# A change to a kernel

A Trainium2 kernel in Tile. Each change is traced through the code before it is run; then its result is given, and at the end why.

## The inputs

From the reference program:

~~~python
kernel_name = 'mk_adj_preln_d2_adj_512_a450c2'
def setup_inputs(seed: int = 0):
    np.random.seed(seed)
    _w = jnp.asarray
    def _rec_inputs():
        import jax
        import jax.numpy as jnp
        _gk = jax.random.key(seed)
        x = -0.0002928 + 1 * jax.random.normal(jax.random.fold_in(_gk, 1), (128, 128, 512), jnp.float32)
        _a = jax.random.bernoulli(jax.random.fold_in(_gk, 2), 0.03125, (128, 128, 128))
        _a = jnp.logical_or(_a, jnp.swapaxes(_a, -1, -2))
        _a = jnp.logical_or(_a, jnp.eye(128, dtype=bool))
        _af = _a.astype(jnp.float32)
        _af = _af * jax.random.uniform(jax.random.fold_in(_gk, 3), (128, 128, 128), jnp.float32, 0.05, 1)
        adj = _af
        _nm = jnp.ones((128, 128), dtype=bool)
        nodemask = jnp.where(_nm, 1.0, 0.0).astype(jnp.float32)
        return x, adj, nodemask
    x, adj, nodemask = _rec_inputs()
    def _L0_gnn_setup():
        import jax, jax.numpy as jnp
        import numpy as np
        B, N, DIN, DOUT, K = (4, 2048, 512, 512, 3)
        key = jax.random.key(seed)
        ks = jax.random.split(key, 8)
        X = jax.random.normal(ks[0], (B, N, DIN), dtype=jnp.float32)
        A = jax.random.uniform(ks[1], (B, N, N), dtype=jnp.float32)
        Wv = jax.random.normal(ks[2], (DIN, DOUT), dtype=jnp.float32) * 0.02
        bv = jax.random.normal(ks[3], (DOUT,), dtype=jnp.float32) * 0.02
        aw = jax.random.normal(ks[4], (2 * DOUT, 1), dtype=jnp.float32) * 0.05
        ab = jax.random.normal(ks[5], (1,), dtype=jnp.float32) * 0.05
        Wk = jax.random.normal(ks[6], (K, DIN, DOUT), dtype=jnp.float32) * 0.02
        bk = jax.random.normal(ks[7], (K, DOUT), dtype=jnp.float32) * 0.02
        return {'X': X, 'A': A, 'Wv': Wv, 'bv': bv, 'aw': aw, 'ab': ab, 'Wk': Wk, 'bk': bk}
    _L0_gnn_all = _L0_gnn_setup()
    _L0_gnn_in = {k: v for k, v in _L0_gnn_all.items() if k in ('Wv', 'bv', 'aw', 'ab', 'Wk', 'bk', )}
    del _L0_gnn_all
    def _L1_gnn_setup():
        import jax, jax.numpy as jnp
        import numpy as np
        B, N, IN_DIM, ATT_DIM = (2, 8192, 512, 512)
        key = jax.random.key(seed)
        k1, k2, k3, k4 = jax.random.split(key, 4)
        X = jax.random.normal(k1, (B, N, IN_DIM), dtype=jnp.float32)
        adj = jax.random.uniform(k2, (B, N, N), dtype=jnp.float32)
        mask = jnp.ones((B, N), dtype=jnp.float32)
        Wqk = jax.random.normal(k3, (IN_DIM, 2 * ATT_DIM), dtype=jnp.float32) / np.sqrt(IN_DIM)
        Wv = jax.random.normal(k4, (IN_DIM, IN_DIM), dtype=jnp.float32) / np.sqrt(IN_DIM)
        return {'X': X, 'adj': adj, 'mask': mask, 'Wqk': Wqk, 'Wv': Wv}
    _L1_gnn_all = _L1_gnn_setup()
    _L1_gnn_in = {k: v for k, v in _L1_gnn_all.items() if k in ('Wqk', 'Wv', )}
    del _L1_gnn_all
    return {
        "x": x,
        "adj": adj,
        "nodemask": nodemask,
        "L0_gnn_Wv": _L0_gnn_in["Wv"],
        "L0_gnn_bv": _L0_gnn_in["bv"],
        "L0_gnn_aw": _L0_gnn_in["aw"],
        "L0_gnn_ab": _L0_gnn_in["ab"],
        "L0_gnn_Wk": _L0_gnn_in["Wk"],
        "L0_gnn_bk": _L0_gnn_in["bk"],
        "L1_gnn_Wqk": _L1_gnn_in["Wqk"],
        "L1_gnn_Wv": _L1_gnn_in["Wv"],
    }
~~~

## The kernel

This version passes the check below. Parts that the changes do not touch are left out, as marked.

~~~python
from contextlib import ExitStack
from functools import partial
import concourse.bass as bass
import concourse.tile as tile
from concourse import mybir
from concourse.masks import make_identity
from concourse._compat import with_exitstack
FP = mybir.dt.float32
AF = mybir.ActivationFunctionType
OP = mybir.AluOpType
AX = mybir.AxisListType
@with_exitstack
def kernel_body(
    ctx: ExitStack,
    tc: tile.TileContext,
    x: bass.AP,
    adj: bass.AP,
    nodemask: bass.AP,
    wv0: bass.AP,
    bv0: bass.AP,
    aw: bass.AP,
    ab: bass.AP,
    wk: bass.AP,
    bk: bass.AP,
    wqk: bass.AP,
    wv1: bass.AP,
    out: bass.AP,
):
    nc = tc.nc
    B, N, D = x.shape
    K = wk.shape[0]
    P = 128
    DC = D // P
    HC = DC // 2
    HD = D // 2
    G = 2
    S32 = 32
    Q = P // S32
    NP = B // G
    EPS = 1e-5
    W2 = HD + 1
    WP = W2 + 3
    assert N == P and B <= P and B % G == 0 and D == 4 * P and K == 3
    NQ = NP // 2
    assert NP % 2 == 0
    const = ctx.enter_context(tc.tile_pool(name="const", bufs=1))
    small = ctx.enter_context(tc.tile_pool(name="small", bufs=3))
    psum = ctx.enter_context(tc.tile_pool(name="psum", bufs=1, space=bass.MemoryType.PSUM))
    dram = ctx.enter_context(tc.tile_pool(name="dram", bufs=3, space=bass.MemoryType.DRAM))
    kept = ctx.enter_context(tc.tile_pool(name="kept", bufs=1))
    layer0 = ExitStack()
    wpool = layer0.enter_context(tc.tile_pool(name="weights0", bufs=1))
    loads = layer0.enter_context(tc.tile_pool(name="loads", bufs=4))
    lefts = layer0.enter_context(tc.tile_pool(name="lefts", bufs=3))
    front = layer0.enter_context(tc.tile_pool(name="front", bufs=2))
    prep_ctx = ExitStack()
    prep = prep_ctx.enter_context(tc.tile_pool(name="prep", bufs=1, side="right"))
    setup_ctx = ExitStack()
    setup = setup_ctx.enter_context(tc.tile_pool(name="setup", bufs=1, side="right"))
    done = {}
    a1, b1, c1, e1, a2, b2, c2, e2 = (psum.tile([P, D], FP, name=n) for n in
                                      ("a1", "b1", "c1", "e1", "a2", "b2", "c2", "e2"))
    set1, set2 = (a1, b1, c1, e1), (a2, b2, c2, e2)
    def behind(what, op, *args, **how):
        with tc.issue_after(done[what]):
            return op(*args, **how)
    def ordered(op, *args, **how):
        with tc.issue_after(done["mm"]):
            done["mm"] = op(*args, **how).ins
    def bcast(ap, offset, n):
        return bass.AP(tensor=ap.tensor, offset=ap.offset + offset, ap=[[0, P], [1, n]])
    xg, ag, agb = {}, {}, {}
    def load_x(p, queue=nc.sync):
        xg[p] = loads.tile([P, G, D], FP, name="xg")
        queue.dma_start(xg[p], x[p * G:(p + 1) * G].rearrange("b n d -> n b d"))
    def load_adj(p):
        s = slice(p * G, (p + 1) * G)
        ag[p] = loads.tile([P, G, N], FP, name="ag", bufs=3)
        nc.sync.dma_start(ag[p], adj[s].rearrange("b n m -> n b m"))
        agb[p] = loads.tile([P, G, Q, S32], FP, name="agb", bufs=2)
        v = adj[s].rearrange("g (q b) (c i) -> c b (g q) i", b=S32, i=S32)
        for c in range(Q):
            nc.gpsimd.dma_start(agb[p][c * S32:(c + 1) * S32].rearrange("p g q i -> p (g q) i"), v[c])
    nc.scalar.preload_act_table_set("natural_log_exp_and_others")
    n2 = DC * 2 * W2
    w2 = kept.tile([P, n2 + 4 * HC * WP], FP, name="w2")
    r2 = w2[:, :n2].rearrange("p (c o) -> p c o", c=DC)
    t2 = w2[:, n2:].rearrange("p (t c o) -> p t c o", t=4, c=HC)[:, :, :, :W2]
    r10 = wpool.tile([P, DC, 2, D], FP, name="r10")
    t10 = wpool.tile([P, 4, HC, D], FP, name="t10")
    rl = prep.tile([P, DC, 2, D], FP, name="rl")
    tl = prep.tile([P, 4, HC, D], FP, name="tl")
    wqk_sb = tl.rearrange("p t c o -> p (t c o)").rearrange("p (c o) -> p c o", c=DC)
    wv0_sb = t10[:, :2].rearrange("p t c o -> p (t c) o")
    wqt = setup.tile([P, DC, Q, DC, S32], FP, name="wqt")
    wkt = setup.tile([P, DC, D], FP, name="wkt")
    aw_bc = setup.tile([P, 2, D], FP, name="aw_bc")
    awj = setup.tile([P, S32], FP, name="awj")
    bkj = setup.tile([P, 2, S32], FP, name="bkj")
    awt = setup.tile([P, S32], FP, name="awt")
    bkt = setup.tile([P, 2, S32], FP, name="bkt")
    nm = setup.tile([B, N], FP, name="nm")
# ... lines 103 to 112 stand in the diff
    nc.gpsimd.dma_start(nm, nodemask)
    nc.gpsimd.dma_start(bkj[:, 0], blocks32(bk, 0, Q, S32))
    nc.gpsimd.dma_start(bkj[:, 1], blocks32(bk, 2 * D, 2 * Q, D // S32))
    ident = const.tile([P, P], FP, name="ident")
    make_identity(nc, ident)
    eps = const.tile([P, 1], FP, name="eps")
    nc.vector.memset(eps, EPS)
    ones = const.tile([P, P], FP, name="ones")
    nc.vector.memset(ones, 1.0)
    bias_a = wpool.tile([P, 2, HD], FP, name="bias_a")
    bias_e = wpool.tile([P, 2, HD], FP, name="bias_e")
    nc.gpsimd.memset(bias_a[:, 0], 0.0)
    nc.gpsimd.memset(bias_e[:, 0], 0.0)
    wcols = [const.tile([P, S32], FP, name=f"wcol{i}") for i in range(3)]
    for t in wcols:
        nc.gpsimd.memset(t, 0.0)
    def rows(dst, w, chunks=range(DC), queue=nc.sync):
        for f in chunks:
# ... lines 131 to 147 stand in the diff
        done["spread"] = nc.tensor.transpose(dst, col.to_broadcast([P, P]), ident).ins
    def combine_steps(r, t):
        def step(i, a, b):
            done["right"] = nc.vector.tensor_sub(t[i], a, b).ins
        return [partial(step, 0, r[0, 1], r[0, 0]), partial(step, 1, r[1, 1], t[0]),
                partial(step, 2, r[1, 1], r[0, 1]), partial(step, 3, r[1, 0], t[1])]
    def combined(r, t):
        return dict(zip((5, 6, 7, 4, 1, 2, 3), t + [r[0, 0], r[1, 0], r[1, 1]]))
    def combine(r, t):
        for step in combine_steps(r, t):
            step()
        return combined(r, t)
    def halves(r, n):
        return {(kh, nh): r[:, kh * HC:(kh + 1) * HC, ..., nh * n:(nh + 1) * n]
                for kh in range(2) for nh in range(2)}
    def pairs(t):
        return [t[:, i].rearrange("p c (k o) -> p c k o", k=2) for i in range(4)]
    cz = const.tile([P, 1], FP, name="cz")
    maskT = const.tile([P, B], FP, name="maskT")
    wscale = const.tile([P, B], FP, name="wscale")
    def warm_whole(bank):
        with tc.issue_after(done["mm"]):
            done["mm"] = nc.tensor.matmul(bank.rearrange("p (k n) -> p k n", n=P), ones,
                                          ones[:, None, :].to_broadcast([P, D // P, P]), start=True, stop=True).ins
    def warm(times, bank, start=True):
        for _ in range(times):
            with tc.issue_after(done["mm"]) if "mm" in done else ExitStack():
                done["mm"] = nc.tensor.matmul(bank[:, :P], ones, ones, start=start, stop=True,
                                              skip_group_check=True).ins
    def over_partitions(dst, col, n):
        return nc.vector.transpose(dst.rearrange("p (j r) -> p j r", r=S32), col[:, :, None].to_broadcast([P, n, S32]))
    def attention_vector_columns():
        done["wk"] = behind("wk", nc.vector.transpose, awt, awj).ins
    def attention_vector(a):
        n = D // S32
        done["wk"] = behind("wk", over_partitions, aw_bc[:, a], awt[:, a * n:(a + 1) * n], n).ins
    def attention_columns():
        ucol = setup.tile([P, 2, DC], FP, name="ucol")
        for f in range(DC):
            for a in range(2):
                junk = front.tile([P, D], FP, name="junk", bufs=1)
                done["u"] = nc.vector.scalar_tensor_tensor(
                    junk, wv0_sb[:, f], 1.0, aw_bc[:, a, :], op0=OP.mult, op1=OP.mult, accum_out=ucol[:, a, f:f + 1]).ins
        for a in range(2):
            at = a * (W2 + HD)
            done["u"] = behind("u", nc.vector.tensor_copy, r2[:, :, at:at + 1], ucol[:, a, :, None]).ins
    ccol = small.tile([P, 2], FP, name="ccol", bufs=1)
    def constant_columns():
        for a in range(2):
            behind("right", nc.vector.scalar_tensor_tensor, awc[:, a], awc[:, a], 1.0, bvc, op0=OP.mult,
                   op1=OP.mult, accum_out=ccol[:, a:a + 1])
        done["right"] = behind("right", nc.vector.tensor_copy, c1[:, D - 1:], ab_bc).ins
    def attention_constant():
        for a in range(2):
            ordered(nc.tensor.matmul, c1[:, D - 1:], ones, ccol[:, a:a + 1], start=False, stop=(a == 1),
                    skip_group_check=True)
        nc.vector.tensor_copy(cz, c1[:, D - 1:])
    def masks():
        ordered(nc.tensor.transpose, c1[:, :B], nm, ident[:B, :B])
        nc.scalar.copy(maskT, c1[:, :B])
        nc.scalar.activation(wscale, maskT, AF.Copy, scale=float(D) ** -0.5)
    def bias_columns():
        n = HD // S32
        v = bkt[:, 0, :2 * n]
        behind("wk", nc.vector.transpose, bkt.rearrange("p s j -> p (s j)"), bkj.rearrange("p s r -> p (s r)"))
        nc.vector.tensor_add(v, v, bkt[:, 0, 2 * n:])
        nc.vector.tensor_add(v, v, bkt[:, 1, :2 * n])
        done["wk"] = nc.vector.tensor_sub(v[:, n:], v[:, n:], v[:, :n]).ins
    def bias():
# ... lines 217 to 242 stand in the diff
            st = small.tile([P, 6], FP, name="st")
            nc.vector.bn_stats(st, src[:, j, :])
            done["aggr"] = nc.vector.bn_aggr(mv[:, j, :], st).ins
        mean, var = mv[:, :, 0], mv[:, :, 1]
        r = small.tile([P, 6, G], FP, name="r")
        behind(gate, nc.scalar.activation, r[:, 0], var, AF.Ln, bias=eps)
        done["ln"] = nc.scalar.activation(r[:, 1], r[:, 0], AF.Exp, scale=-0.5).ins
        if middle:
            middle()
        behind(last if middle else "warm", nc.vector.tensor_mul, r[:, 2], r[:, 1], r[:, 1])
        nc.vector.scalar_tensor_tensor(r[:, 3], var, EPS, r[:, 2], op0=OP.add, op1=OP.mult)
        nc.vector.tensor_scalar(r[:, 4], r[:, 3], -0.5, 1.5, op0=OP.mult, op1=OP.add)
        rs = small.tile([P, 2, G], FP, name="rs")
        nc.vector.tensor_mul(rs[:, 0], r[:, 1], r[:, 4])
        done["rs"] = nc.vector.scalar_tensor_tensor(rs[:, 1], mean, -1.0, rs[:, 0], op0=OP.mult, op1=OP.mult).ins
        return rs
    def norm_relu(src, permuted=False, rs=None):
        rs = statistics(src) if rs is None else rs
        h = front.tile([P, G, D], FP, name="h")
        for j in range(G):
            to, at = h[:, j, :], src[:, j, :]
            if permuted:
                to, at = unpermuted(to), at.rearrange("p (c f a) -> p c f a", c=DC, f=Q)
            done["h"] = nc.scalar.activation(to, at, AF.Relu, bias=rs[:, 1, j:j + 1], scale=rs[:, 0, j:j + 1]).ins
        return h
    def unpermuted(h):
        return h.rearrange("p (f c a) -> p c f a", c=DC, f=Q)
    HV, LEFT, Y2, PZ, T, TT, X1, HV2, FW = ({} for _ in range(9))
    H2D, ATD, X1D = ([dram.tile(shape, FP, name=f"{name}{p}", bufs=1) for p in range(NP)]
                     for name, shape in (("h2d", [G, P, D]), ("atd", [P, G, N]), ("x1d", [G, P, D])))
    FD = [dram.tile([P, 8, G, HC, N], FP, name=f"fd{q}", bufs=1) for q in range(NQ)]
    FACTORS = (1, 5, 2, 6, 3, 7, 4)
    SLOT = {1: 0, 5: 1, 2: 2, 6: 3, 4: 5, 3: 6, 7: 7}
    L21 = 4
    def by_blocks(h, hd=None):
        hd = dram.tile([G, P, D], FP, name="hd") if hd is None else hd
        nc.sync.dma_start(hd.rearrange("g n d -> n g d"), h)
        hv = front.tile([P, G, Q, P], FP, name="hv")
        v = hd.rearrange("g (q b) (c i) -> c b (g q) i", b=S32, i=P)
        for c in range(DC):
            at = hv[c * S32:(c + 1) * S32].rearrange("p g q i -> p (g q) i")
            done["hv"] = nc.sync.dma_start(at, v[c]).ins
        return hv
    def transposed(hv, dst):
        for j in range(G):
            nc.vector.transpose(dst[:, j].rearrange("p f (n b) -> p f n b", n=Q),
                                hv[:, j].rearrange("p n (f a) -> p f n a", f=Q))
    def transposed_by_pe(h, dst, banks):
        for j in range(G):
            pt = banks[j].rearrange("p (f n) -> p f n", f=Q)
            for f in range(Q):
                ordered(nc.tensor.transpose, pt[:, f, :], h[:, j, f * P:(f + 1) * P], ident)
            (nc.vector.tensor_copy if j else nc.scalar.copy)(dst[:, j], pt)
    def left_sums(hT):
        blocks = {(j, kh): hT[:, j, kh * HC:(kh + 1) * HC].rearrange("p c n -> p (c n)")
                  for j in range(G) for kh in range(2)}
        s = lefts.tile([P, 4, HC * N], FP, name="sx")
        nc.vector.tensor_add(s[:, 0], blocks[1, 0], blocks[1, 1])
        nc.vector.tensor_sub(s[:, 1], s[:, 0], blocks[0, 0])
        nc.vector.tensor_sub(s[:, 2], blocks[0, 0], blocks[1, 0])
        done["left"] = nc.vector.tensor_sub(s[:, 3], blocks[0, 1], s[:, 1]).ins
        return dict(zip((5, 6, 7, 3, 1, 2, 4), [s[:, i] for i in range(4)] +
                        [blocks[0, 0], blocks[0, 1], blocks[1, 1]]))
    def strassen(banks, left, right, s, first, ends, steps={}, gate="warm", second="warm", seventh="warm"):
        w = right[1].shape[2:]
        a, b, c, e = (t[:, :w[0]] if len(w) == 1 else t for t in banks)
        def product(bank, i, start=False):
            if len(w) > 1:
                bank = bank.rearrange("p (k o) -> p k o", k=w[0])
            for k in range(HC):
                ordered(nc.tensor.matmul, bank, left[i][:, k * P:(k + 1) * P], right[i][:, k],
                        start=(start and k == 0), stop=(k == HC - 1), skip_group_check=True)
# ... lines 315 to 317 left out
        done["ba"] = behind(second, nc.scalar.copy, b, a).ins
        product(e, 5, first)
        done["s"] = behind(gate, nc.scalar.copy, s[:, 0], e).ins
        product(b, 6)
        done["u2"] = behind("s", nc.scalar.copy, c, b).ins
# ... lines 323 to 325 left out
        done["s7"] = behind(seventh, nc.scalar.copy, s[:, 1], c).ins
# ... lines 327 to 331 left out
    def norm0(p, rs=None):
        h = norm_relu(xg[p], rs=rs)
        HV[p] = by_blocks(h)
    def begin(p):
        hT = lefts.tile([P, G, DC, N], FP, name="x")
        transposed(HV.pop(p), hT)
        LEFT[p] = left_sums(hT)
    def for_layer1(p):
        q, second = divmod(p, 2)
        if p == 0:
            FW[0] = left.tile([P, 8, G, HC, N], FP, name="fw")
        f = FW[0]
        blocks, hv = f[:, L21:SLOT[4] + 1] if second else f[:, 0:SLOT[2] + 1:2], HV2.pop(p)
        for j in range(G):
            for k in range(2):
                done["c12"] = nc.vector.transpose(blocks[:, k, j].rearrange("p f (n b) -> p f n b", n=Q),
                                                  hv[:, j].rearrange("p n (k f a) -> p k f n a", k=2, f=HC)[:, k]).ins
# ... lines 349 to 360 left out
        at = {o: fv[:, i] for o, i in SLOT.items()}
# ... lines 362 to 365 left out
    def y2(p, steps={}, gate=None, after="ln"):
        add = partial(behind, gate, nc.vector.tensor_add) if gate else nc.vector.tensor_add
        y = Y2[p] = front.tile([P, G, 2, WP], FP, name="y2")[:, :, :, :W2]
        s = front.tile([P, 2, WP * 2], FP, name="s", bufs=1)[:, :, :W2]
        def y00(a):
            done["y00"] = behind(after if gate else "warm", nc.scalar.copy, y[:, 0, 0], a).ins
        def y10(c):
            done["y10"] = nc.scalar.copy(y[:, 1, 0], c).ins
        strassen(set2, LEFT[p], right2, s, True, {
# ... lines 375 to 378 left out
        if p > 1:
            t = small.tile([P, G, S32], FP, name="pzt", bufs=1)
            behind(gate or "warm", nc.vector.transpose, t, y[:, :, 0, :S32])
            d = dram.tile([G, Q, S32], FP, name="pzd")
            nc.gpsimd.dma_start(d.rearrange("g q b -> q g b"), t[::S32])
            PZ[p] = front.tile([P, G, N], FP, name="pz")
            done["pzq"] = nc.gpsimd.dma_start(PZ[p].rearrange("p g n -> p (g n)"), bcast(d, 0, G * N)).ins
        else:
            PZ[p] = a2[:, :G * N].rearrange("p (g n) -> p g n", g=G)
# ... lines 388 to 395 left out
    def attention_exp(p, early_work=None, gate="warm"):
        y, pz = Y2[p], PZ.pop(p)
        z = Z[p] = front.tile([P, G, N], FP, name="z", bufs=1)
        for j in range(G):
            done["pz"] = behind(gate, nc.vector.tensor_scalar, z[:, j, :], pz[:, j, :], y[:, j, 1, HD:], cz,
# ... lines 401 to 403 left out
        done["lrelu"] = behind("left" if early_work else "pz", nc.vector.scalar_tensor_tensor, z, z, 0.2, z,
                               op0=OP.mult, op1=OP.max).ins
        done["z"] = behind("warm" if gate == "warm" else "ln", nc.scalar.activation, z, z, AF.Exp).ins
# ... lines 407 to 413 left out
    def attention_t(p, gate="warm"):
        a, z = ag.pop(p), Z.pop(p)
        d = small.tile([P, 2, G], FP, name="d")
        for j in range(G):
            behind(gate, nc.vector.scalar_tensor_tensor, z[:, j, :], z[:, j, :], 1.0, a[:, j, :], op0=OP.mult,
# ... lines 419 to 426 left out
    def t_by_blocks(p):
        t, td = T.pop(p), dram.tile([G, P, N], FP, name="td")
        done["td"] = nc.sync.dma_start(td.rearrange("g n m -> n g m"), t).ins
        tv = front.tile([P, D], FP, name="junk", bufs=1)[:, :G * N].rearrange("p (g q i) -> p g q i", g=G, q=Q)
        TV[p] = tv
        v = td.rearrange("g (q b) (c i) -> c b (g q) i", b=S32, i=S32)
        for c in range(Q):
            done["tv"] = nc.sync.dma_start(tv[c * S32:(c + 1) * S32].rearrange("p g q i -> p (g q) i"), v[c]).ins
# ... lines 435 to 439 left out
    def masked(p, gate):
        aT = MASKED.pop(p)
        for j in range(G):
            b = p * G + j
            behind(gate, nc.scalar.activation, aT[:, j, :], aT[:, j, :], AF.Copy, scale=maskT[:, b:b + 1])
        nc.sync.dma_start(ATD[p], aT)
    def t_transposed(p):
        t, tt = T.pop(p), front.tile([P, G, N], FP, name="tt", bufs=1)
        pt = (a1 if p == NP - 1 else a2)[:, :G * N].rearrange("p (g n) -> p g n", g=G)
        for j in range(G):
            ordered(nc.tensor.transpose, pt[:, j, :], t[:, j, :], ident)
        nc.scalar.copy(tt, pt)
        TT[p] = tt
    def seed_a():
        nc.scalar.copy(a1, bias_a.rearrange("p k o -> p (k o)"))
    def seed_e():
        nc.scalar.copy(e1, bias_e.rearrange("p k o -> p (k o)"))
    def bias_last(bank, bias):
        part = bank[:, HD:]
        nc.vector.tensor_add(part, part, bias[:, 1])
# ... lines 460 to 464 left out
    def y10(p, steps):
        s = front.tile([P, 2, WP * 2], FP, name="s", bufs=1)[:, :, :D]
        def end12(b, t):
            done["c12"] = behind("tt" if 1 < p < NP - 1 else "rs" if p else "t", nc.vector.tensor_add, b, b, t).ins
        def end11(e, t):
            sums = p > 2 and p % 2
            if sums:
                behind("rs" if p < NP - 1 else "t", outer_left_sums)
            done["e"] = behind("sums" if sums else "rs" if p else "t", nc.vector.tensor_add, e, e, t).ins
# ... lines 474 to 478 left out
        strassen(own_set(p), LEFT.pop(p), right10, s, p == NP - 1, {
# ... lines 480 to 482 left out
            (1, 0): lambda c: None}, steps, "warm" if p else "z",
            second="h2" if 1 < p < NP - 1 else "warm")
    def inner(p):
        y = Y2.pop(p)
        z = front.tile([P, G, 2, HD], FP, name="zz", bufs=1)
        for j, nh, bank in blocks1(p):
            ordered(nc.tensor.matmul, bank[:, :HD], TT[p][:, j, :], y[:, j, nh, 1 - nh:W2 - nh], start=False,
                    stop=True, skip_group_check=True)
            nc.scalar.copy(z[:, j, nh], bank[:, :HD])
        return z
    def outer(p, z):
        tt, xs = TT.pop(p), xg.pop(p)
        hb = X1[p] = front.tile([P, G, D], FP, name="x1")
        for j, nh, bank in blocks1(p):
            ordered(nc.tensor.matmul, bank[:, HD:], tt[:, j, :], z[:, j, nh], start=False, stop=True,
                    skip_group_check=True)
        for j, nh, bank in blocks1(p):
            at = slice(nh * HD, (nh + 1) * HD)
            done["x1"] = nc.vector.scalar_tensor_tensor(hb[:, j, at], bank[:, HD:], 0.0, xs[:, j, at],
                                                        OP.max, OP.add).ins
        done["x1d"] = nc.sync.dma_start(X1D[p].rearrange("g n d -> n g d"), hb).ins
    def norm2(p):
        if p not in RS2:
            norm2_statistics(p, "s7")
        rs = RS2.pop(p)
        h = behind("s7", norm_relu, X1[p], rs=rs)
        done["h2"] = done["h"]
        if p < NP - 2:
            HV2[p] = by_blocks(h, H2D[p])
        else:
            nc.sync.dma_start(H2D[p].rearrange("g n d -> n g d"), h)
    RS2 = {}
    def norm2_statistics(p, gate="u2", middle=None):
        RS2[p] = statistics(X1[p], gate, middle)
        done["rs2"] = done["rs"]
    rightl = {}
    RWD = {o: dram.tile([P, 7, HD], FP, name=f"rwd{o}", bufs=1) for o in FACTORS}
    FIRST = 1 + 2 * DC
    LAST = FIRST + 4 * len(FACTORS)
    PIECES = [(o, slice(i, 7 if i == 5 else i + 1)) for o in FACTORS[:4] for i in range(6)]
    OUTER = ({(kh, k): rl[:, kh * HC:(kh + 1) * HC, k] for kh in range(2) for k in range(2)}, [tl[:, i] for i in range(4)])
    STAGED = {}
    def prepare(o, i, stage):
        r = {(k, h): rightl[o][:, k, h * HD:(h + 1) * HD] for k in range(2) for h in range(2)}
        if i == 0:
            STAGED[o] = stage.tile([P, 4, HD], FP, name="stage")
        t = STAGED[o]
        def store():
            behind("pzq", nc.gpsimd.dma_start, RWD[o][:, i], t[:, i])
            if i < 3:
                behind("pzq", nc.gpsimd.dma_start, RWD[o][:, 4 + i], r[((0, 0), (1, 0), (1, 1))[i]])
        return combine_steps(r, [t[:, j] for j in range(4)])[i:i + 1], store
    INNER = {5: 0, 6: 1, 7: 2, 3: 3}
    RIGHT = {5: 0, 6: 1, 7: 2, 4: 3, 1: 4, 2: 5, 3: 6}
    F, IN, H2, AT = {}, {}, {}, {}
    def put(engine, op, *args, **how):
        if engine in done:
            with tc.issue_after(done[engine]):
                done[engine] = op(*args, **how).ins
        else:
            done[engine] = op(*args, **how).ins
    def dve(op, *args, **how):
        put("dve", op, *args, **how)
    def act(op, *args, **how):
        put("act", op, *args, **how)
    def pool(op, *args, **how):
        put("pool", op, *args, **how)
    def sync(*args):
        put("sync", nc.sync.dma_start, *args)
    def swdge(*args, **how):
        put("pool", nc.gpsimd.dma_start, *args, **how)
    def load_left(q, load, halves=(0, 1)):
        if q not in F:
            F[q] = f0 if q % 2 == 0 else back[2].tile([P, 8, G, HC, N], FP, name="f")
        for i in halves:
            half = slice(SLOT[4] if i else 0, 8 if i else L21)
            load(F[q][:, half].rearrange("p o j k n -> p (o j k n)"),
                 FD[q][:, half].rearrange("p o j k n -> p (o j k n)"))
    def inner_sums(q, factors, space=None):
        first, n = min(SLOT[o] for o in factors), len(factors)
        v = F[q][:, first:first + n]
        s = early.tile([P, 4, n, N], FP, name=f"in{first}") if space is None else space.rearrange(
            "p o j k n -> p (o j k n)")[:, :4 * n * N].rearrange("p (i o n) -> p i o n", i=4, o=n)
        b = {(j, k): v[:, :, j, k] for j in range(G) for k in range(2)}
        for o in factors:
            IN[q, o] = s[:, :, SLOT[o] - first]
        return [lambda: dve(nc.vector.tensor_add, s[:, 0], b[1, 0], b[1, 1]),
# ... lines 570 to 604 stand in the diff
    constant_columns()
    with tc.issue_after(done["right"]):
        right10 = combine(halves(r10, HD), pairs(t10))
    with tc.issue_after(done["right"]), tc.issue_after(done["m"]):
        y2(0, {7: attention_constant})
        seed_a()
        seed_e()
        spread_columns(0)
        attention(0)
    with tc.issue_after(done["hv"]):
        load_x(3)
        load_adj(2)
    RS0 = {}
    for p in range(NP):
        weights, weights_end = [], None
        if DC < p <= 2 * DC:
            weights = combine_steps(*OUTER)[p - DC - 1:p - DC]
            weights_end = lambda: rightl.update(combined(*OUTER))
        elif FIRST <= p < LAST:
            o, i = divmod(p - FIRST, 4)
            weights, weights_end = prepare(FACTORS[o], i, stage)
        def between():
            if p == 0:
                RS0[2] = behind("t", statistics, xg[2])
                behind("rs", begin, 1)
                return
            if p + 2 < NP:
                behind("t", begin, p + 2)
            if p + 3 < NP:
                RS0[p + 3] = behind("left", statistics, xg[p + 3],
                                    middle=(lambda: [behind("aggr", step) for step in weights]) if weights else None, last="right")
        if p == NP - 1:
            behind("aggr", attention_t, p)
        def norms():
            at = p + 3 if p else 2
            if at < NP:
                behind("s7", norm0, at, RS0.pop(at))
        steps = {1: between, 3: norms}
        if p in T:
            steps[2] = lambda: t_transposed(p)
        if p > 1:
            steps[5] = lambda: masked(p, "ba")
        if p == NP - 1:
            steps[1] = lambda: bias_last(a2, bias_a)
            steps[5] = lambda: (bias_last(e2, bias_e), masked(p, "ba"))
        y10(p, steps)
        if 0 < p < NP - 1:
            behind("c12", for_layer1, p - 1)
        if LAST < p <= LAST + len(PIECES):
            o, i = PIECES[p - LAST - 1]
            behind("fd", nc.gpsimd.dma_start, RW[o][:, i], RWD[o][:, i])
        if p == NP - 2:
            f0 = w2[:, :8 * G * HC * N].rearrange("p (o j k n) -> p o j k n", o=8, j=G, k=HC)
            for slot in (0, SLOT[4]):
                done["c12"] = behind("c12", nc.vector.tensor_copy, f0[:, slot, 0, 0, :1],
                                     FW[0][:, SLOT[4], 1, 1, N - 1:]).ins
            load_left(0, lambda *args: behind("pzq", nc.gpsimd.dma_start, *args))
            attention_exp(p + 1, gate="c12")
            attention_adj(p + 1)
        if p == NP - 1:
            for step in inner_sums(0, FACTORS[:4]):
                behind("c12", step)
        z = inner(p)
        if p == 0:
            y2(1, {2: lambda: RS0.update({3: behind("left", statistics, xg[3], "u2")})})
# ... lines 670 to 672 left out
        behind("c12" if p else "left", outer, p, z)
        if p + 4 < NP:
            load_x(p + 4)
        if 0 < p <= DC:
            behind("x1d", rows, rl[:, :, 1], wv1, (p - 1,))
        if p == 0:
            setup_ctx.close()
            left = layer0.enter_context(tc.tile_pool(name="left", bufs=1))
            stage_ctx = ExitStack()
            stage = stage_ctx.enter_context(tc.tile_pool(name="stage", bufs=2, side="right"))
        if p + 2 < NP:
            def ahead():
                attention_exp(p + 1, gate="aggr")
# ... lines 686 to 699 left out
        if p == LAST:
# ... lines 701 to 703 left out
            RW = {o: early.tile([P, 7, HD], FP, name=f"rw{o}") for o in FACTORS[:4]}
# ... lines 705 to 711 left out
    back = [ctx.enter_context(tc.tile_pool(name=f"back{i}", bufs=1)) for i in range(4)]
    def begin_quad(q):
        S[q] = [back[0].tile([P, 2, D], FP, name=f"s{i}") for i in (1, 2)]
        C[q] = back[3 if q % 3 else 0].tile([P, 4, G, 2, HD], FP, name="c", bufs=2 if q % 3 else 1)
        W[q] = wcols[q % 3]
    def load_rest(q, load):
        H2[q] = back[2 + q % 2].tile([P, 2, G, D], FP, name="h2")
        AT[q] = back[3 * (q % 2)].tile([P, 2, G, N], FP, name="at")
# ... lines 720 to 725 left out
    for o in FACTORS[4:]:
        RW[o] = back[1].tile([P, 7, HD], FP, name=f"rw{o}")
        swdge(RW[o], RWD[o])
    load_left(1, swdge)
    F[NQ - 1] = back[3].tile([P, 8, G, HC, N], FP, name="f31")
    def load_blocks(p):
        at = F[NQ - 1][:, 6:8].rearrange("p o j k n -> p o (j k n)")
        v = H2D[p].rearrange("g (q b) (c i) -> c b (g q) i", b=S32, i=P)
        for c in range(DC):
            sync(at[c * S32:(c + 1) * S32].rearrange("p g (q i) -> p (g q) i", q=Q), v[c])
        return at.rearrange("p g (q i) -> p g q i", q=Q)
    def block_transposes(second, hv):
        f = F[NQ - 1]
        blocks = f[:, L21:SLOT[4] + 1] if second else f[:, 0:SLOT[2] + 1:2]
        def one(k, j):
            dve(nc.vector.transpose, blocks[:, k, j].rearrange("p f (n b) -> p f n b", n=Q),
                hv[:, j].rearrange("p n (k f a) -> p k f n a", k=2, f=HC)[:, k])
# ... lines 743 to 745 left out
        at = {o: fv[:, i] for o, i in SLOT.items()}
# ... lines 747 to 750 left out
    def copy(to, at):
        act(nc.scalar.copy, to, at)
    def one_round(q, banks, factors, s, ends, direct=False, early=None):
        n = len(factors)
        a, b, c, e = (t[:, :n * HD] for t in banks)
        s = s[:, :, :n * HD]
        v = [t.rearrange("p (s d) -> p s d", s=n) for t in (a, b, c, e)]
        sv = s.rearrange("p k (s d) -> p k s d", s=n)
        def product(bank, i, start=False):
            for at, o in enumerate(factors):
                ordered(nc.tensor.matmul, bank[:, at * HD:(at + 1) * HD], left1(q, o, i), RW[o][:, RIGHT[i]],
                        start=start and at == 0, stop=True, skip_group_check=True)
        def p1():
            product(a, 1, True)
            copy(b, a)
        def p5():
# ... lines 767 to 769 left out
            else:
                copy(s[:, 0], e)
        def p6():
            product(b, 6)
            copy(c, b)
# ... lines 775 to 777 left out
        def p7():
# ... lines 779 to 783 left out
            else:
                copy(s[:, 1], c)
# ... lines 786 to 796 left out
    def plain_ends(to):
        return {(0, 0): lambda a: copy(to(0, 0), a),
                (1, 1): lambda e, t: dve(nc.vector.tensor_add, to(1, 1), e, t),
                (0, 1): lambda b, t: dve(nc.vector.tensor_add, to(0, 1), b, t),
                (1, 0): lambda c: copy(to(1, 0), c)}
    def adding_ends(to, other, last=False):
# ... lines 803 to 813 left out
    def together(first, second, work={}):
        for i, steps in enumerate(zip(first, second)):
# ... lines 816 to 819 left out
    def peaks(w, pw, at=0):
# ... lines 821 to 837 left out
        at = 3 * 2 * G + pair * G + j
        act(nc.scalar.activation, v, v, AF.Copy, scale=W[q][:, at:at + 1])
    def spread_scores(col):
        t = small.tile([P, S32], FP, name="pwt", bufs=1)
        dve(nc.vector.transpose, t, col)
        d = dram.tile([S32, Q, S32], FP, name="pwd")
        sync(d.rearrange("g q b -> q g b"), t)
        dst = back[3].tile([P, 2 * G, N], FP, name="pw")
        sync(dst.rearrange("p g n -> p (g n)"), bcast(d, 0, 2 * G * N))
        return dst
    def scores(q, pair, y):
        for j in range(G):
            junk = back[0].tile([P, D], FP, name="junk")
# ... lines 851 to 862 left out
    def aggregate(q):
        AGG[q] = back[0].tile([P, 2, G, D], FP, name="agg")
        for i, bank in enumerate((a1, a2, e1, e2)):
            pair, j = divmod(i, 2)
            ordered(nc.tensor.matmul, bank, AT[q][:, pair, j], H2[q][:, pair, j], start=True, stop=True)
            copy(AGG[q][:, pair, j], bank)
# ... lines 869 to 879 left out
    def last_block(q):
        behind = IN[q + 1, LATE[0]][:, 3, :1] if q + 2 < NQ else W[q][:, 2 * G - 1:2 * G]
        pool(nc.gpsimd.tensor_copy, gate, behind)
# ... lines 883 to 891 left out
    gate = small.tile([P, 1], FP, name="gate", bufs=1)
    sums = inner_sums(0, LATE)
    for q in range(NQ - 1):
# ... lines 895 to 906 left out
        together(one_round(q, set1, (1, 5), s1, plain_ends(lambda i, j: c[:, 0:2, i, j])),
                 one_round(q, set2, (2, 6), s2, adding_ends(
                     lambda i, j: c[:, 2:4, i, j],
                     lambda i, j: c[:, 0:1, i, j].to_broadcast([P, 2, HD]))),
# ... lines 911 to 943 left out
        if q == NQ - 2:
            del hooks[5], hooks[6]
            sums = inner_sums(NQ - 1, LATE, back[2].tile([P, 8, G, HC, N], FP, name="f"))
# ... lines 947 to 960 left out
    x1 = back[2].tile([P, 2, G, D], FP, name="h2")
# ... lines 962 to 970 left out
    def first_copied(i, j):
        def end(bank):
            copy(c_(0, i, j), bank[:, 0])
# ... lines 974 to 990 left out
    def second_p5():
        t = s2[:, 0].rearrange("p (k d) -> p k d", k=2)
        pool(nc.gpsimd.tensor_add, c[:, 1, :, 1], c[:, 0, :, 1], t[:, 0:1].to_broadcast([P, G, HD]))
        pool(nc.gpsimd.tensor_add, c[:, 3, :, 1], c[:, 1, :, 1], t[:, 1:2].to_broadcast([P, G, HD]))
# ... lines 995 to 998 left out
    def a_h2(g):
        pair, j = divmod(g, 2)
        bank = (a2, e2, b2, c2)[g]
        ordered(nc.tensor.matmul, bank, AT[q][:, pair, j], H2[q][:, pair, j], start=True, stop=True)
        if pair:
            copy(AGG[q][:, j], bank)
    def spread_columns_of(w, bank, at, n):
        spread = bank[:, :n * N] if n > G else bank[:, HD:]
        spread = spread.rearrange("p (g n) -> p g n", g=n)
        for j in range(n):
            ordered(nc.tensor.transpose, spread[:, j], w[:, at + j:at + j + 1].to_broadcast([P, P]), ident)
        return peaks(w, spread, at)
    AGG[q] = back[0].tile([P, G, D], FP, name="agg")
    def score(pair, j, y):
        junk = back[0].tile([P, D], FP, name="junk")
        b, at = (2 * q + pair) * G + j, pair * G + j
        dve(nc.vector.scalar_tensor_tensor, junk, AGG[q][:, j] if pair else (a2, e2)[j], wscale[:, b:b + 1],
# ... lines 1016 to 1029 left out
    soft[2] = spread_columns_of(W[prior], e1, 0, 2 * G)
# ... lines 1031 to 1043 left out
    soft[0] = spread_columns_of(W[q], a1, 0, G)
# ... lines 1045 to 1060 left out
    def both(i, j):
        to = c[:, 1::2, i, j]
        return lambda bank, *t: dve(nc.vector.tensor_add, to, bank.to_broadcast([P, 2, HD]), to)
    def p5_of_r5(k):
        pool(nc.gpsimd.tensor_add, c[:, k, :, 1], c[:, k, :, 1], s1[:, 0:1, :HD].to_broadcast([P, G, HD]))
    corners = ((0, 0), (1, 1), (0, 1), (1, 0))
    r4 = one_round(q, set1, (4,), s1, {at: on_s7(*at) for at in corners},
                   early=lambda e: in_place(c[:, 0, :, 1])(e.to_broadcast([P, G, HD])))
    r5 = one_round(q, set2, (5,), s1, {at: both(*at) for at in corners}, direct=True)
    def seeded(i, j):
        return lambda bank, *t: ordered(nc.tensor.matmul, bank[:, 0], ident, c_(1, i, j), start=False, stop=True,
                                        skip_group_check=True)
    r3 = one_round(q, set1, (3,), s1, {(0, 0): seeded(0, 0), (0, 1): seeded(0, 1), (1, 0): seeded(1, 0),
                                       (1, 1): lambda bank: in_place(c_(1, 1, 1))(bank[:, 0])},
                   early=lambda e: in_place(c[:, 1, :, 1])(e.to_broadcast([P, G, HD])))
    def finish(pair, j, queue, *halves):
        r, at = x1[:, pair, j], 3 * 2 * G + pair * G + j
        for half, v in halves or [(slice(0, D), c[:, 2 * pair + 1, j].rearrange("p h d -> p (h d)"))]:
# ... lines 1079 to 1095 left out
    lower, upper = slice(0, HD), slice(HD, D)
    steps((r5, 3), (r3, 0), (r5, 4), (r3, 1), (r5, 5))
    soft[1] = spread_columns_of(W[q], e2, G, G)
# ... lines 1099 to 1105 left out
    finish(0, 0, nc.scalar, (lower, a1[:, :HD]), (upper, b1[:, :HD]))
# ... lines 1107 to 1109 left out
    finish(0, 1, nc.sync, (upper, c_(1, 1, 1)), (lower, c1[:, :HD]))
_INS = ['x', 'adj', 'nodemask', 'L0_gnn_Wv', 'L0_gnn_bv', 'L0_gnn_aw', 'L0_gnn_ab', 'L0_gnn_Wk',
        'L0_gnn_bk', 'L1_gnn_Wqk', 'L1_gnn_Wv']
def kernel(**inputs):
# ... lines 1114 to 1120 left out
    for name in _INS:
        a = _np.ascontiguousarray(inputs[name])
        arrays[f"in_{name}_dram"] = a
        args.append(nc.dram_tensor(f"in_{name}_dram", a.shape, _mybir.dt.from_np(a.dtype), kind="ExternalInput").ap())
    args.append(nc.dram_tensor("out_0_dram", inputs['x'].shape, _mybir.dt.float32, kind="ExternalOutput").ap())
# ... lines 1126 to 1129 left out
~~~

## The check

Each version is built for the chip and then run in the instruction-level simulator with its race detector on. The run must end, and the outputs must be finite and agree with the reference within bounds. A version can fail by a data race, a semaphore race, a deadlock, NaN or inf, wrong values, a read of memory that it has not written, or a refusal by the build. The simulator fills memory that was never written with NaN and refuses most reads of bytes that still belong to an earlier tile. Tile gives a tile its slot at its first write; tiles of one tag take their slots in the order in which the code first writes them, while other ready work may be reordered; a deadlock over slots is found when the kernel is built.

## Change 1, to the kernel above

~~~diff
--- before.py
+++ after.py
@@ -103,10 +103,14 @@
     ab_bc = setup.tile([P, 1], FP, name="ab_bc")
     awc = setup.tile([P, 2, DC], FP, name="awc")
     bvc = setup.tile([P, DC], FP, name="bvc")
+    for oh in range(2):
+        for ch in range(2):
+            part = [bass.AP(tensor=wqk.tensor, offset=wqk.offset + (ch * HC + c) * P * 2 * D + oh * HD,
+                            ap=[[2 * D, P], [D, 2], [1, HD]]) for c in range(HC)]
+            for c in range(HC):
+                nc.sync.dma_start(wqk_sb[:, ch * HC + c].rearrange("p (a o) -> p a o", a=2)[:, :, oh * HD:(oh + 1) * HD],
+                                  part[c])
     load_x(0)
-    for c in range(DC):
-        nc.sync.dma_start(wqk_sb[:, c], wqk[c * P:(c + 1) * P])
-    load_x(1)
     def blocks32(ap, offset, times, n):
         return bass.AP(tensor=ap.tensor, offset=ap.offset + offset, ap=[[0, times], [S32, n], [1, S32]])
     nc.scalar.dma_start(awj, blocks32(aw, 0, Q, S32))
@@ -131,17 +135,19 @@
             queue.dma_start(dst[:, f], bass.AP(tensor=w.tensor, offset=w.offset + f * S32 * D,
                                                ap=[[P * D, DC], [D, S32], [1, D]]))
     gate = setup.tile([P, 1], FP, name="gate")
-    done["gate"] = nc.gpsimd.tensor_copy(gate, wqk_sb[:, 2, :1]).ins
+    done["gate"] = nc.gpsimd.tensor_copy(gate, wv0_sb[:, DC - 1, :1]).ins
     weights0 = [(wv0_sb, wv0), (r2[:, :, 1:1 + D], wk[2])] + [(r10[:, :, k], wk[1 - k]) for k in range(2)]
+    for dst, w in weights0[:2]:
+        rows(dst, w)
+        if dst is wv0_sb:
+            load_x(1)
     with tc.issue_after(done["gate"]):
-        for dst, w in weights0[:2]:
+        for dst, w in weights0[2:]:
             rows(dst, w, range(HC, DC), nc.gpsimd)
         nc.gpsimd.dma_start(bvc, bv0.rearrange("(p c) -> p c", c=DC))
         nc.gpsimd.dma_start(awc, aw.rearrange("(a p c) o -> p a (c o)", a=2, c=DC))
         nc.gpsimd.dma_start(ab_bc, bcast(ab, 0, 1))
-        for dst, w in weights0[2:]:
-            rows(dst, w, range(HC, DC), nc.gpsimd)
-    for dst, w in weights0:
+    for dst, w in weights0[2:]:
         rows(dst, w, range(HC))
     load_x(2)
     def spread(dst, col):
@@ -217,26 +223,31 @@
         n = HD // S32
         for i, to in enumerate((bias_a, bias_e)):
             behind("wk", over_partitions, to[:, 1], bkt[:, 0, i * n:(i + 1) * n], n)
-    def weights_transposed(chunks):
-        banks = [a2, e2, a1, b1, c1, e1]
-        for c in chunks:
-            for a in range(2):
-                bank = banks[(c * 2 + a) % len(banks)]
-                pt = bank.rearrange("p (o i) -> p o i", o=DC)
-                for o in range(DC):
-                    at = a * D + o * P
-                    ordered(nc.tensor.transpose, pt[:, o, :], wqk_sb[:, c, at:at + P], ident)
-                if a:
-                    done["wk"] = behind("wq" if c == HC else "wk", nc.scalar.copy if c == HC else nc.vector.tensor_copy, wkt[:, :, c * P:(c + 1) * P], pt).ins
-                else:
-                    done["wq"] = behind("wq", nc.scalar.copy, wqt[:, :, :, c, :], pt.rearrange("p o (f a) -> p o f a", f=Q)).ins
-    def score_matrix(f):
+    def weights_transposed(ch, oh, banks):
+        for a, bank in enumerate(banks):
+            pt = bank.rearrange("p (k n) -> p k n", n=P)
+            for c in range(HC):
+                for o in range(HC):
+                    at = a * D + (oh * HC + o) * P
+                    ordered(nc.tensor.transpose, pt[:, o * HC + c if a else c * HC + o, :],
+                            wqk_sb[:, ch * HC + c, at:at + P], ident)
+            if a:
+                done["wk"] = behind("wk", nc.vector.tensor_copy,
+                                    wkt[:, oh * HC:(oh + 1) * HC, ch * HD:(ch + 1) * HD],
+                                    bank.rearrange("p (o n) -> p o n", o=HC)).ins
+            else:
+                done["wq"] = behind("wq", nc.scalar.copy,
+                                    wqt[:, oh * HC:(oh + 1) * HC].rearrange("p o f c a -> p (o f) c a")[
+                                        :, :, ch * HC:(ch + 1) * HC],
+                                    bank.rearrange("p (c o a) -> p o c a", c=HC, a=S32)).ins
+    def score_matrix(f, oh):
         bank = set1[f]
-        for o in range(DC):
+        for o in range(oh * HC, (oh + 1) * HC):
             ordered(nc.tensor.matmul, bank, wqt[:, o, f].rearrange("p c a -> p (c a)"), wkt[:, o],
-                    start=(o == 0), stop=(o == DC - 1))
+                    start=(o == 0), stop=(o == DC - 1), skip_group_check=True)
         done["m"] = done["mm"]
-        nc.scalar.copy(rl[:, f, 0], bank)
+        if oh:
+            done["wq"] = behind("wq", nc.scalar.copy, rl[:, f, 0], bank).ins
     def statistics(src, gate="warm", middle=None, last="aT"):
         mv = small.tile([P, G, 2], FP, name="mv")
         for j in range(G):
@@ -570,35 +581,37 @@
                 lambda: dve(nc.vector.tensor_sub, s[:, 1], s[:, 0], b[0, 0]),
                 lambda: dve(nc.vector.tensor_sub, s[:, 2], b[0, 0], b[1, 0]),
                 lambda: dve(nc.vector.tensor_sub, s[:, 3], b[0, 1], s[:, 1])]
-    warm(7, e2)
+    warm(1, e2)
     warm_whole(b2)
-    done["warm"] = done["mm"]
+    warm_whole(c2)
+    done["warm"] = done["wk"] = done["wq"] = done["mm"]
+    weights_transposed(0, 0, (a2, e2))
+    weights_transposed(1, 0, (c1, e1))
+    attention_vector_columns()
+    attention_vector(0)
+    weights_transposed(0, 1, (a2, e2))
+    attention_vector(1)
+    score_matrix(0, 0)
+    masks()
+    score_matrix(1, 0)
+    weights_transposed(1, 1, (a2, e2))
     h0_rs = statistics(xg[0])
-    done["wk"], done["wq"] = done["rs"], done["ln"]
-    weights_transposed(range(1))
+    score_matrix(2, 0)
+    score_matrix(3, 0)
     h0 = behind("wq", norm_relu, xg[0], True, h0_rs)
     done["wq"] = done["h"]
-    attention_vector_columns()
-    attention_vector(0)
-    warm_whole(c2)
-    weights_transposed(range(1, 2))
-    attention_vector(1)
-    bias_columns()
-    warm(2, b2, False)
-    weights_transposed(range(2, 3))
-    warm(2, b2, False)
-    weights_transposed(range(3, 4))
+    score_matrix(0, 1)
     hT0 = lefts.tile([P, G, DC, N], FP, name="x")
-    transposed_by_pe(h0, hT0, (a1, b1))
-    masks()
+    transposed_by_pe(h0, hT0, (a2, e2))
+    behind("wk", attention_columns)
+    LEFT[0] = behind("u", left_sums, hT0)
+    behind("left", bias_columns)
     bias()
     rs1 = behind("wk", statistics, xg[1], "wq")
-    LEFT[0] = left_sums(hT0)
-    behind("left", attention_columns)
     for p in range(2):
         load_adj(p)
-    for f in range(Q):
-        score_matrix(f)
+    for f in range(1, Q):
+        score_matrix(f, 1)
     behind("wq", norm0, 1, rs1)
     with tc.issue_after(done["u"]):
         right2 = combine(halves(r2, W2), [t2[:, i] for i in range(4)])
~~~

### Trace

1. Inventory of the diff.
   - Hunk 1: the `wqk` load becomes eight DMAs in (oh, ch, c) order into `wqk_sb` (a view of `tl`). `load_x(0)` follows them, and `load_x(1)` leaves this place.
   - Hunk 2: the source of the `gate` copy changes from `wqk_sb[:, 2, :1]` to `wv0_sb[:, DC - 1, :1]` (a view of `t10`). `rows` of `weights0[:2]` moves whole to the sync queue, with `load_x(1)` after the first. Of `weights0`, the gpsimd block handles only `weights0[2:]`.
   - Hunk 3: `weights_transposed(ch, oh, banks)` and `score_matrix(f, oh)` work by halves. They touch `wqt`, `wkt`, `rl` and banks a1, b1, c1, e1, a2, e2.
   - Hunk 4: reorder of the opening, with new warm-up matmuls, banks (a2, e2) for `transposed_by_pe`, and `attention_columns` before `left_sums`.

2. Hunk 1, shapes. `wqk_sb` is `tl` flattened: 4·2·512 = 4096 elements, with c = 4 and 1024 per chunk. For (oh, ch, c) = (0, 0, 0) the source starts at offset 0 with `[[1024,128],[512,2],[1,256]]`, and the destination is chunk 0, both a, columns 0:256. For (1, 1, 1) the source starts at chunk 3 plus 256, and the destination is chunk 3, columns 256:512 of each a. The eight pieces cover 4·2·512 columns exactly once. Both sides are [128, 2, 256], and the partition comes from dim 0 as the Trainium skill's SBUF page requires. Is any byte of `wqk_sb` left out? None is.

3. Hunk 2, the gate. The line is `done["gate"] = nc.gpsimd.tensor_copy(gate, wv0_sb[:, DC - 1, :1]).ins`. The read is of `wv0_sb[:, 3, 0]`, where `wv0_sb = t10[:, :2].rearrange("p t c o -> p (t c) o")`, so it is `t10[:, 1, 1, 0]`, 128 partitions. Who has written those bytes before this line?
   - `t10 = wpool.tile(...)` only names the tile.
   - In hunk 1 the writers go to `wqk_sb` (that is `tl`), `xg` and `awj`. The later printed lines write `nm`, `bkj`, `ident`, `eps`, `ones`, `bias_a`, `bias_e` and `wcols`.
   - `rows` is only defined there; it is a function whose body issues `queue.dma_start(dst[:, f], ...)` when called.
   - The first call with `wv0_sb` is `for dst, w in weights0[:2]: rows(dst, w)`, and it comes two statements after the gate copy, since `weights0` itself is built after it.
   - The first lines left out of the print are 315 to 317, so no unseen writer sits between.

   In the code before the change the same copy read `wqk_sb[:, 2, :1]`, which the `wqk` loop had already filled. The new source has no producer when the copy is traced.

4. Could the scheduler repair this by running the copy after the loads? Tile derives dependencies from access history in program order. The copy is an earlier reader and the `rows` DMA to chunk 3 is a later writer, so the only edge between them is write-after-read: the DMA must wait for the copy, never the reverse. The copy also has no `issue_after`. It therefore reads those bytes of `t10` before their first write on every schedule. `t10` gets its slot at its first write, and whether or not other chunks are loaded first, at the copy the bytes that it reads are unwritten. The finding is a read of memory never written.

5. Does the gate still matter elsewhere? `gate` only orders the gpsimd block through `with tc.issue_after(done["gate"])`; its value is not used in the printed lines. NaN in it would not reach the output, but the read itself is what the check refuses.

6. Rest of hunk 2. `weights0[:2]` receives all DC chunks on sync. `weights0[2:]` receives chunks 2 and 3 on gpsimd and 0 and 1 on sync. Every chunk is loaded once. `load_x(0)`, then `load_x(1)`, then `load_x(2)` keep the order of first writes of tag `xg`. This closes by the counts.

7. Hunk 3, layouts. For a = 0 the transpose goes to slot `c * HC + o`, and the copy reads `"p (c o a) -> p o c a"` with c = 2, a = 32, so its o has 8 values: 2 o by 4 f. That matches `"p o f c a -> p (o f) c a"` with c limited to two. For a = 1 the slot is `o * HC + c`, and the copy reads `(o n)` with n = 256 into `wkt[:, oh*2:oh*2+2, ch*256:...]`. Both agree.

8. `score_matrix(f, 0)` uses o = 0, 1 and needs both `ch` for `oh` = 0; the first two `weights_transposed` calls write these before `score_matrix(0, 0)`. `score_matrix(f, 1)` uses o = 2, 3; calls (0, 1) and (1, 1) precede `score_matrix(0, 1)`. Is any open sum overwritten between its halves? a1, opened by (0, 0), is finished by (0, 1) with no other use between; b1 likewise. c1 serves `weights_transposed(1, 0)` and then `masks()` before `score_matrix(2, 0)` opens it. e1 serves `weights_transposed(1, 0)` before `score_matrix(3, 0)`. The later transposes go to a2 and e2. Start flags fall at o = 0 only, and each sum owns its bank, so the PSUM page's zero-region rule clears no other sum.

9. Hunk 4. `done["wk"] = done["wq"] = done["mm"]` is a TensorE instruction. An `issue_after` on it binds only TensorE instructions, so the first vector and scalar copies lose only an ordering hint, while their data dependencies stay. `attention_columns` reads `aw_bc`, both halves of which are written by `attention_vector(0)` and `(1)` earlier, and `wv0_sb`, loaded by `rows` by then. `hT0` is written by `transposed_by_pe` before `left_sums`. No second fault appears.

10. Weighing: the read in step 3 is certain on every schedule and is at the very start of the kernel, before any output depends on anything. The other rewritten parts agree with their consumers. The forecast is a failure by a read of never-written memory at the `gate` copy; a refusal by the builder of a read before the tile's first write is the nearest alternative.

Verdict before the run: it reads memory that it has not written, or goes out of bounds (chance of passing: 3 in 100).

### Result

The version read memory that it had not written, or went out of bounds.

~~~text
RuntimeError: Attempt to read data for sbuf tensor t10_98 (id: 8) accessed memory that's uninitialized
~~~

## Trying a fix

Step 3 found it: `t10_98` in the message is the tile `t10` beneath `wv0_sb`, read by the `gate` copy before any `rows` call. The copy has to follow the load of chunk `DC - 1` and still precede the gated gpsimd block.

~~~diff
--- before.py
+++ after.py
@@ -136,5 +136,4 @@
                                                ap=[[P * D, DC], [D, S32], [1, D]]))
     gate = setup.tile([P, 1], FP, name="gate")
-    done["gate"] = nc.gpsimd.tensor_copy(gate, wv0_sb[:, DC - 1, :1]).ins
     weights0 = [(wv0_sb, wv0), (r2[:, :, 1:1 + D], wk[2])] + [(r10[:, :, k], wk[1 - k]) for k in range(2)]
     for dst, w in weights0[:2]:
@@ -142,4 +141,5 @@
         if dst is wv0_sb:
             load_x(1)
+    done["gate"] = nc.gpsimd.tensor_copy(gate, wv0_sb[:, DC - 1, :1]).ins
     with tc.issue_after(done["gate"]):
         for dst, w in weights0[2:]:
~~~

After the loop over `weights0[:2]`, the copy becomes a true reader of the fourth `rows` DMA into `wv0_sb`, and Tile makes it wait for that load. The sync loads it depends on need nothing from the gpsimd queue, so no cycle of waits arises. No tile or byte is added. What remains is a fault in the reordered opening that the early stop hid; the trace's steps on banks and layouts hold, so a pass is likely. Chance of passing: 87 in 100.

The patched version passed the check.

The run confirms the cause and the patched version as a whole; it was not run on a chip. The patch cures the fault: the gate copy now depends on the `rows` load of the last chunk of `wv0_sb`. Nothing of the change is given up, and the gpsimd loads still queue behind the gate. Hunks 1, 3 and 4 passed only together with it, so none is proven alone. The try's words "What remains is a fault in the reordered opening" name only a possibility: the check found no such fault.

## Why change 1 failed

Tile takes dependencies from access history in program order, so a read waits only for writers that the code issues above it. Before the change the same copy read `wqk_sb[:, 2, :1]`, filled by the `wqk` loop above it, and that order protected the line.

On a chip, not run, the printed code uses only the ordering of this `gate` tile, never its value. The copy would bring in stale bytes that nothing consumes, and the gated loads could merely start early. So the checker objects and the numbers would not suffer.

The trace in hindsight. Steps 3 and 4 decided it, and both hold. One slip, with no bearing on the verdict: step 1 says hunk 4 comes "with new warm-up matmuls", but the diff cuts `warm(7, e2)` to `warm(1, e2)`, moves `warm_whole(c2)` earlier and drops two `warm(2, b2, False)` calls. The patched version keeps the rewritten transposes and score halves of steps 7 to 9, so its pass settles for the simulator that they hold no fault the check sees.

To carry over. When a change redirects a gating copy to a different tile, check that the new tile's writer is issued above the copy in the code, because Tile orders a read only behind writes already traced.
